# A change to a kernel

A Trainium2 kernel in Tile. Each change is traced through the code before it is run; then its result is given, and at the end why.

## The inputs

From the reference program:

~~~python
kernel_name = 'mk_conv_preact_d4_conv_nhwc128_35ac63'
~~~

The reference program's inputs, by name, type and shape:

~~~text
x: float32 [4, 56, 56, 128]
L0_conv_wq: float32 [128, 128]
L0_conv_bq: float32 [128]
L0_conv_wk: float32 [128, 128]
L0_conv_bk: float32 [128]
L0_conv_wv: float32 [128, 128]
L0_conv_bv: float32 [128]
L0_conv_wo: float32 [128, 128]
L0_conv_bo: float32 [128]
L0_conv_w1: float32 [128, 512]
L0_conv_b1: float32 [512]
L0_conv_w2: float32 [512, 128]
L0_conv_b2: float32 [128]
L0_conv_g1: float32 [128]
L0_conv_be1: float32 [128]
L0_conv_g2: float32 [128]
L0_conv_be2: float32 [128]
L1_conv_We: float32 [128, 256]
L1_conv_be: float32 [128]
L1_conv_Wn: float32 [128, 256]
L1_conv_bn: float32 [128]
L2_conv_wK: float32 [2, 1, 32, 16, 16, 2]
L2_conv_wKs: float32 [32, 1]
L2_conv_bKs: float32 [32]
L2_conv_wQ: float32 [2, 1, 32, 16, 16, 2]
L2_conv_wQs: float32 [32, 1]
L2_conv_bQs: float32 [32]
L2_conv_wV: float32 [2, 1, 32, 16, 16, 2]
L2_conv_wVs: float32 [32, 1]
L2_conv_bVs: float32 [32]
L2_conv_wP: float32 [2, 32, 1, 32, 32, 2]
L2_conv_wPs: float32 [1, 32]
L2_conv_bPs: float32 [1]
L2_conv_wM0: float32 [2, 1, 1, 32, 32, 2]
L2_conv_wM0s: float32 [1, 1]
L2_conv_bM0s: float32 [1]
L2_conv_wM1: float32 [2, 1, 1, 32, 32, 2]
L2_conv_wM1s: float32 [1, 1]
L2_conv_bM1s: float32 [1]
L2_conv_norm_g: float32 [6]
L2_conv_norm_b: float32 [6]
L3_conv_W: float32 [128, 128, 3, 1]
L3_conv_b: float32 [128]
~~~

## The kernel

This version passes the check below. Parts that the changes do not touch are left out, as marked.

~~~python
import functools
import math
from contextlib import ExitStack
import numpy as np
import concourse.bacc as bacc
import concourse.bass as bass
import concourse.tile as tile
from concourse import mybir
from concourse.bass_utils import run_bass_kernel_spmd
F32 = mybir.dt.float32
AF = mybir.ActivationFunctionType
ALU = mybir.AluOpType
AX = mybir.AxisListType
PSUM = bass.MemoryType.PSUM
DRAM = bass.MemoryType.DRAM
P = 128
B = 4
HH = 56
# ... lines 19 to 59 left out
def pack(arrays):
    rest, parts, places = {}, {}, {}
    for n, a in arrays.items():
        p = pack_of(n)
        if p is None:
            rest[n] = a
            continue
        flat = a.reshape(len(a), -1)
        c = sum(f.shape[1] for f in parts.setdefault(p, []))
        parts[p].append(np.pad(flat, ((0, P - len(a)), (0, 0))))
        places.setdefault(p, []).append((n, a.shape, c))
    return {**rest, **{"pack_" + p: np.concatenate(f, 1) for p, f in parts.items()}}, places
# ... lines 72 to 151 left out
def layer_norm(k, pool, psum, src, dst, g, be):
    nc = k.nc
    for j0 in range(0, NBLK, 4):
# ... lines 155 to 167 left out
        for q, j in enumerate(js):
# ... lines 169 to 171 left out
            nc.scalar.activation(dst[:, blk(j)], dst[:, blk(j)], AF.Identity, bias=be)
def evac(k, i, out, ps, bias):
    if i % 2:
        k.nc.scalar.activation(out, ps, AF.Identity, bias=bias)
# ... lines 176 to 182 left out
def window_attention(k, w, xw, xf):
    nc, tc = k.nc, k.tc
    scale = 1.0 / math.sqrt(32.0)
    with ExitStack() as es:
        big = es.enter_context(tc.tile_pool(name="w_big", bufs=1))
        wk = es.enter_context(tc.tile_pool(name="w_wk", bufs=2))
# ... lines 189 to 209 left out
        for p0 in range(0, NPAIR, 4):
# ... lines 211 to 222 left out
            nc.vector.tensor_reduce(red, smf, AX.X, ALU.max)
            nc.gpsimd.tensor_sub(smf, smf, bc(red, 2, T2))
            nc.scalar.activation(smf, smf, AF.Exp, scale=scale)
            den = wk.tile([T2, 16], F32, tag="den", name="w_den")
            nc.vector.tensor_reduce(den, smf, AX.X, ALU.add)
# ... lines 228 to 248 left out
def fast_windows(k, w, xw, xf, mr, shift, beside, Q, K, V, h1, inverse):
    nc, tc = k.nc, k.tc
    scale = 1.0 / math.sqrt(32.0)
    heads = [slice(32 * h, 32 * h + 32) for h in range(4)]
    halves = [slice(0, 64), slice(64, P)]
    N = 8 * WIN
# ... lines 255 to 258 left out
    with ExitStack() as es:
        big = es.enter_context(tc.tile_pool(name="w_big", bufs=1))
        wk = es.enter_context(tc.tile_pool(name="w_wk", bufs=2))
# ... lines 262 to 283 left out
        turns = 0
        def bank():
            nonlocal turns
            if source:
                return source[0]()
            turns += late
            if turns % 2:
# ... lines 291 to 294 left out
        def norm(g):
            out, x = fixed[g % BUFS][0][:, :N], xw[:, g * N:(g + 1) * N]
            if g < 2:
                nc.scalar.activation(out, x, AF.Identity, bias=shift, scale=mr[:, 1:2])
            else:
                apply_norm(k, out, x, mr)
        def project(g):
# ... lines 302 to 311 left out
            nc.scalar.activation(kT[:, :N], pk[:, :N], AF.Identity, bias=w.bk)
# ... lines 313 to 315 left out
        def score(g):
# ... lines 317 to 324 left out
            nc.scalar.activation(pT[:, :16 * WIN].rearrange("p (a n) -> p a n", a=2), ss[:, :, :8 * WIN], AF.Exp,
                                 scale=scale, bias=k.wkeys)
# ... lines 327 to 369 left out
        def root(i):
            nc.scalar.activation(inverse[:, i, :], roots[i][:, :N], AF.Sqrt, scale=1024.0, bias=eps)
# ... lines 372 to 380 left out
        def attended(g):
            nonlocal chunk
            b = group(g)
            for dst, wt, bias in ((Q, w.fq, w.fbq), (K, w.fk, w.fbk)):
                pm = bank()
                nc.tensor.matmul(pm[:, :N], wt, h1[:, b], start=True, stop=True)
                nc.scalar.activation(dst[:, b], pm[:, :N], AF.Identity, bias=bias)
# ... lines 388 to 399 left out
        def step(root):
            nonlocal root_next
            if begun and (root or not root_next):
                root_next = next(steps, None) == "root"
# ... lines 404 to 424 left out
        while not root_next and next(steps, "end") not in ("root", "end"):
# ... lines 426 to 430 left out
        for _ in steps:
            pass
    rest = [((attended, 2),), ((divide, 3),)] + [((attended, g), (divide, g + 1)) for g in range(3, 7)]
    rest.append(((attended, 7),))
    def finish(n):
        for stage, g in rest[n]:
            stage(g)
    def use(banks):
        source.append(banks)
        return finish, len(rest)
    return use
def global_attention(k, w, xf):
    nc, tc = k.nc, k.tc
    scale = 1.0 / math.sqrt(32.0)
    with ExitStack() as es:
        big = es.enter_context(tc.tile_pool(name="a_big", bufs=1))
        wk = es.enter_context(tc.tile_pool(name="a_wk", bufs=3))
# ... lines 448 to 474 left out
        for p in range(2):
            rows = slice(0, 97)
            for c in range(NKC):
                cs = slice(c * KC, (c + 1) * KC)
                for j in range(NBLK):
                    for i in range(2):
                        pm = psum.tile([P, 512], F32, tag="mm", name="a_p1")
                        nc.tensor.matmul(pm[:KC, :NB], qa[rows, p, i, cs], ka[rows, p, blk(j)], start=True, stop=True)
                        nc.vector.tensor_reduce(mx7[:, c, i, j:j + 1], pm[:KC, :NB], AX.X, ALU.max)
            mx = wk.tile([KC, NKC, 2], F32, name="a_mx")
            nc.vector.tensor_reduce(mx, mx7, AX.X, ALU.max)
# ... lines 486 to 493 left out
            for j in range(NBLK):
                po = psum.tile([P, 512], F32, tag="acc", name="a_po")
                for c in range(NKC):
# ... lines 497 to 501 left out
                    nc.scalar.activation(pT, ss[:, :, :NB], AF.Exp, scale=scale)
# ... lines 503 to 506 left out
                for i in range(2):
# ... lines 508 to 511 left out
                    nc.scalar.activation(oT[o, blk(j)], oT[o, blk(j)], AF.Identity, bias=w.bv[o])
# ... lines 513 to 523 left out
def fast_layer(k, w, xw, xf, x1, st, beside, mr, shift):
    nc, tc = k.nc, k.tc
    scale = 1.0 / math.sqrt(32.0)
    heads = [slice(32 * h, 32 * h + 32) for h in range(4)]
    half = (slice(0, 64), slice(64, 128))
    with ExitStack() as es:
# ... lines 530 to 537 left out
        wk = es.enter_context(tc.tile_pool(name="f_wk", bufs=2))
# ... lines 539 to 542 left out
        blocks = [Env() for _ in range(NBLK)]
        queue, ready = [], []
# ... lines 545 to 584 left out
        def values(room):
            while ready and room > 0:
                j, c, part = ready.pop(0)
                if room == 1 and part == WHOLE:
                    part = slice(0, NB // 2)
                    ready.insert(0, (j, c, slice(NB // 2, NB)))
# ... lines 591 to 593 left out
        def remainder(j):
# ... lines 595 to 599 left out
            nc.scalar.activation(blocks[j].p24, ss[:, 0:2, :NB], AF.Exp, scale=scale)
        def finish(j, left=None):
# ... lines 602 to 616 left out
            def rest():
# ... lines 618 to 621 left out
            if j == NBLK - 1:
                return rest
            rest()
# ... lines 625 to 631 left out
        def deviation(i0, m, n):
# ... lines 633 to 636 left out
            nc.scalar.activation(r, pm[:32 * m, n, :NB], AF.Sqrt, scale=1024.0, bias=eps[:32 * m])
# ... lines 638 to 645 left out
        N = 8 * WIN
        parts = [slice(wi * N, (wi + 1) * N) for wi in range(8)]
        made = {}
        def hidden(wi):
            hT = made[wi] = ring[:, 4 * (wi % 2):4 * (wi % 2) + 4, :N]
            for f in range(4):
                nc.tensor.matmul(pm[:, f, :N], w.f1[:, f * P:(f + 1) * P], oT[:, parts[wi]], start=True, stop=True)
# ... lines 653 to 661 left out
        def result(wi):
            ts, hT = parts[wi], made.pop(wi)
# ... lines 664 to 682 left out
        with tc.manual_schedule(engines={mybir.EngineType.PE, mybir.EngineType.Activation, mybir.EngineType.DVE}):
            t, special, n_bank = 0, 0, 0
            def scores(n):
# ... lines 686 to 694 left out
                nc.scalar.activation(ring[:, slot:slot + m, :], ss[:, :m, :NB], AF.Exp, scale=scale)
# ... lines 696 to 704 left out
            for n in range(n_rest):
# ... lines 706 to 708 left out
                ready.extend(queue)
                queue.clear()
            turn = 0
            while t < 96 * NBLK:
                scores(0)
                scores(1)
                room = ROOM[turn % 4] + (len(ready) > 3)
# ... lines 716 to 721 left out
                ready.extend(queue)
                queue.clear()
                if special < NBLK and t >= 96 * special + 7 and (not special or hasattr(blocks[special - 1], "raw")):
# ... lines 725 to 730 left out
                    if not j:
                        ready.append((0, 24, WHOLE))
                    else:
                        started = hasattr(blocks[j], "po")
                        finish(j - 1, j if started else None)
                        if not started:
                            ready.append((j, 24, WHOLE))
# ... lines 738 to 740 left out
            while ready:
# ... lines 742 to 781 left out
        for i, (n, bias) in enumerate((("bvo", w.bo), ("fbq", w.bq), ("fbk", w.bk), ("fbv", w.bv))):
# ... lines 783 to 792 left out
def norm_steps(k, x, b, wk, psum):
# ... lines 794 to 814 left out
    for o in (slice(0, 4 * NB), slice(4 * NB, TOK)):
        nc.scalar.activation(sq[:, o], x[:, o], AF.Square, bias=t[:, 0:1], scale=mr[:, 1:2])
    k.squares[b] = sq
    yield
def input_norms(k, x, pool, wk, psum, weights):
# ... lines 820 to 834 left out
    def longest(b):
        for n in range(NBLK * b // 4, (NBLK * b + NBLK) // 4):
            nc.vector.tensor_reduce(tops[:, n:n + 1], banks.pop(n)[:, :NB], AX.X, ALU.max)
    ps = psum.tile([1, 2, 2, 2, P], F32, tag="z_p", name="z_p", bufs=1)
    def fill(n):
        for _ in range(n):
# ... lines 841 to 843 left out
    work = weights(ps)
    for _ in range(NBLK + 1):
        next(steps[0])
    for b in range(1, B):
        for n in range(NBLK + 1):
            next(steps[b])
            if n in (1, 4):
                next(steps[b - 1])
# ... lines 852 to 854 left out
            if n == 5 and b == 3:
                next(work)
# ... lines 857 to 860 left out
    next(steps[3])
    products(2)
    longest(2)
    next(steps[3])
    next(work)
    next(work)
# ... lines 867 to 869 left out
    nc.vector.tensor_reduce(top, tops, AX.X, ALU.max)
# ... lines 871 to 873 left out
    next(work)
    nc.vector.tensor_reduce(k.longest, pt[0:1, :P], AX.X, ALU.max)
    fill(4)
def score_bounds(k, w, bounds, wk, ps, limits=(76.0, 64.0)):
# ... lines 878 to 890 left out
        for i, (wt, bias) in enumerate(((w.wq, w.bq), (w.wk, w.bk))):
# ... lines 892 to 904 left out
    for layer in range(2):
        norm = wk.tile([1, 2, 2, 4], F32, name="z_norm%d" % layer, bufs=1)
        both, limit = bounds[layer]
        nc.vector.tensor_reduce(norm, both.rearrange("p i a (h d) -> p i a h d", h=4), AX.X, ALU.add)
        bounds[layer] = norm, limit
    yield
def scores_are_small(k, bounds, pool, wk):
# ... lines 912 to 921 left out
    nc.vector.tensor_reduce(top, most.rearrange("p a h -> p (a h)"), AX.X, ALU.max)
# ... lines 923 to 925 left out
def mlp(k, w, xf, xw, x1, st):
    nc, tc = k.nc, k.tc
    N = 8 * WIN
    with ExitStack() as es:
        big = es.enter_context(tc.tile_pool(name="m_big", bufs=1))
        wk = es.enter_context(tc.tile_pool(name="m_wk", bufs=2))
        psum = es.enter_context(tc.tile_pool(name="m_ps", bufs=2, space=PSUM))
        y = big.tile([P, TOK], F32, name="m_y")
        parts = [slice(wi * N, (wi + 1) * N) for wi in range(8)]
        def hidden(ts):
            hT = wk.tile([P, 4, N], F32, name="m_hT")
            for f in range(4):
                ph = psum.tile([P, 512], F32, tag="mm", name="m_ph", bufs=4)
                nc.tensor.matmul(ph[:, :N], w.f1[:, f * P:(f + 1) * P], y[:, ts], start=True, stop=True)
                nc.scalar.activation(hT[:, f, :], ph[:, :N], AF.Gelu, bias=w.fb1[:, f:f + 1])
            return hT
        es.enter_context(tc.manual_schedule(engines={mybir.EngineType.PE, mybir.EngineType.Activation,
                                                     mybir.EngineType.DVE}))
        squares, roots = {}, {}
        root = wk.tile([P, 1], F32, name="m_root")
        nc.scalar.activation(root, k.eps, AF.Sqrt)
        def central(wi):
            pc = psum.tile([P, 512], F32, tag="mm", name="m_pc", bufs=4)
            yb = y[:, parts[wi]]
            nc.tensor.matmul(pc[:, :N], k.centre, xf[:, parts[wi]], start=True, stop=True)
            squares[wi] = wk.tile([P, N], F32, name="m_sq", bufs=3)
            if wi < 4:
                nc.scalar.activation(squares[wi], pc[:, :N], AF.Square)
                nc.vector.tensor_copy(yb, pc[:, :N])
            else:
                nc.scalar.copy(yb, pc[:, :N])
                nc.gpsimd.tensor_mul(squares[wi], yb, yb)
        def deviation(wi):
            pv = psum.tile([P, 512], F32, tag="v", name="m_pv")
            nc.tensor.matmul(pv[:, :N], k.ones_c, squares.pop(wi), start=True, stop=True)
            roots[wi] = wk.tile([P, N], F32, name="m_r", bufs=8)
            nc.scalar.activation(roots[wi], pv[:, :N], AF.Sqrt, bias=k.eps)
        def divide(wi):
            if wi < 8:
                r = roots.pop(wi)
                nc.vector.reciprocal(r, r)
                nc.vector.tensor_mul(y[:, parts[wi]], y[:, parts[wi]], r)
        for n in range(10):
            if n < 8:
                central(n)
            if 1 <= n < 5:
                deviation(n - 1)
            elif n > 5:
                deviation(n - 2)
            if n == 3:
                divide(0)
        divide(1)
        divide(2)
        def image_rows(wi, i0, i1):
            r0 = (7 * wi + 3 + i0) % HH
            return x1[:, r0:r0 + i1 - i0, :]
        def statistics(wi):
            for i0, i1 in (((0, 7),) if wi < 7 else ((0, 4), (4, 7))):
                nc.vector.bn_stats(st[:, wi + (i0 > 0), :], image_rows(wi, i0, i1).rearrange("p l n -> p (l n)"))
        def windows(t):
            return t.rearrange("p (w i j) -> p w i j", w=8, i=7)
        ahead = hidden(parts[0])
        for wi, ts in enumerate(parts):
            hT = ahead
            if wi < 7:
                ahead = hidden(parts[wi + 1])
            else:
                nc.scalar.activation(root, k.eps, AF.Sqrt)
            po = psum.tile([P, 512], F32, tag="acc", name="m_po")
            for f in range(4):
                nc.tensor.matmul(po[:, :N], w.w2[:, f, :], hT[:, f, :], start=(f == 0), stop=(f == 3))
            divide(wi + 3)
            if wi < 7:
                nc.vector.scalar_tensor_tensor(xf[:, ts], po[:, :N], w.b2, xf[:, ts], ALU.add, ALU.add)
                if wi:
                    statistics(wi - 1)
                add, a, x = nc.gpsimd.tensor_add, windows(xf[:, ts]), windows(xw[:, ts])
            else:
                nc.vector.scalar_tensor_tensor(xf[:, ts], xf[:, ts], w.b2, xw[:, ts], ALU.add, ALU.add)
                statistics(6)
                add, a, x = nc.vector.tensor_add, windows(xf[:, ts]), windows(po[:, :N])
            for i0, i1 in (((0, 7),) if wi < 7 else ((0, 4), (4, 7))):
                rows = image_rows(wi, i0, i1)
                add(rows[:, :, 3:52].rearrange("p i (w j) -> p w i j", w=7), a[:, 0:7, i0:i1, :], x[:, 0:7, i0:i1, :])
# ... lines 1010 to 1016 stand in the diff
    M = HH // 4
    quarters = [slice(32 * q, 32 * q + 32) for q in range(4)]
    with ExitStack() as es:
        big = es.enter_context(tc.tile_pool(name="e_big", bufs=1))
        wk = es.enter_context(tc.tile_pool(name="e_wk", bufs=2))
        psum = es.enter_context(tc.tile_pool(name="e_ps", bufs=1, space=PSUM))
        def bank():
            return psum.tile([P, 512], F32, tag="mm", name="e_mm")
        xg = big.tile([P, TOK], F32, name="e_xg")
        shift = wk.tile([P, 1], F32, name="e_shift", bufs=1)
        ready = {}
        def normed(j):
            if j < 2:
                apply_norm(k, xg[:, blk(j)], xf[:, blk(j)], mr)
            elif j < NBLK:
                nc.scalar.activation(xg[:, blk(j)], xf[:, blk(j)], AF.Identity, bias=shift, scale=mr[:, 1:2])
        def project(j):
            if j >= NBLK:
                return
            pa = [psum.tile([P, 512], F32, name="e_pa", bufs=4) for r in range(4)]
            pc = psum.tile([P, 512], F32, tag="e_pc", name="e_pc", bufs=2)
            def first(r):
                nc.tensor.matmul(pa[r][:, :NB], w.W1[:, r, :], xg[:, blk(j)], start=True, stop=True)
            first(0)
            xm = xg[:, blk(j)].rearrange("p (l m) -> p l m", l=8)
            for r, o in enumerate(quarters):
                for q in range(4):
                    nc.tensor.matmul(pc[quarters[q], 8 * M * r:8 * M * (r + 1)].rearrange("p (l m) -> p l m", l=8),
                                     w.nW2[:, o], xm[:, :, M * q:M * (q + 1)], start=True, stop=True)
            for r in range(1, 4):
                first(r)
            c = wk.tile([P, 4, 8, M], F32, name="e_c")
            a = wk.tile([P, 4, NB], F32, name="e_a")
            ready[j] = pc, pa, c, a
        def evacuate(j, part):
            if j >= NBLK:
                return
            pc, pa, c, a = ready[j]
            for r in range(2 * part, 2 * part + 2):
                nc.scalar.activation(a[:, r, :], pa[r][:, :NB], AF.Identity, bias=w.be[:, r:r + 1])
                if r == 0:
                    nc.scalar.copy(c.rearrange("p r l m -> p (r l m)"), pc[:, :NB])
            if part == 1:
                nc.scalar.activation(xf[:, blk(j)], xf[:, blk(j)], AF.Identity, bias=w.bn)
        def terms(j, m, t, r0, r1, e):
            pc, _, c, a = ready[j]
            if e == "d":
                c = pc[:, :NB].rearrange("p (r l m) -> p r l m", r=4, l=8)
            cm = bc(c[:, r0:r1, :, m], 3, HH)
            am = a[:, r0:r1, :].rearrange("p r (l n) -> p r l n", l=8)
            if e == "d":
                nc.vector.tensor_tensor(t, am, cm, ALU.max)
            else:
# ... lines 1070 to 1075 stand in the diff
        def begun(j):
            po = psum.tile([P, 512], F32, tag="mm", name="e_po")
            nc.tensor.matmul(po[:, :NB], w.Wn[:, 0, :], xg[:, blk(j)], start=True, stop=False)
            return po
        def output(j, sums, po=None):
            if po is None:
                po = begun(j)
            nc.tensor.matmul(po[:, :NB], w.Wn[:, 1, :], sums, start=False, stop=True)
            return po
        def finish(j, po):
            nc.vector.scalar_tensor_tensor(xf[:, blk(j)], po[:, :NB], w.nbn, xf[:, blk(j)], ALU.max, ALU.add)
        with tc.manual_schedule(engines={mybir.EngineType.PE, mybir.EngineType.Activation, mybir.EngineType.DVE}):
            idle = psum.tile([P, 512], F32, tag="e_pc", name="e_idle", bufs=2)
            def fill(n):
                for _ in range(n):
                    nc.tensor.matmul(idle[:, :3 * P], k.ident, bc(k.ones, 1, 3), start=True, stop=True)
            mr = group_norm_factors(k, wk, bank, st, fill)
            nc.vector.tensor_scalar(shift, mr[:, 0:1], mr[:, 1:2], -1.0, ALU.mult, ALU.mult)
            for j in range(2):
                normed(j)
            project(0)
            for part in range(2):
                evacuate(0, part)
            project(1)
            last = po = None
# ... lines 1101 to 1113 stand in the diff
                             [g for g, e in enumerate(turns) if e == "d"][:3] + [turns.index("p")]}
                    for r in range(4):
                        for g, t in early.items():
                            terms(j, ms[g], t[:, r:r + 1], r, r + 1, turns[g])
                for g, e in enumerate(turns):
# ... lines 1119 to 1131 stand in the diff
                                             start=(g == 0), stop=(g == len(turns) - 1))
                    if g == 3 and po is not None:
                        finish(j - 2, po)
                    if g == 5:
                        evacuate(j + 1, 0)
                    if g == 7:
                        evacuate(j + 1, 1)
                    if g == 10:
                        normed(j + 2)
                    if g == 6 and end:
                        po = output(*last)
                    if g == 9 and end:
                        finish(j - 1, po)
                    if g == 11:
                        for r in range(4):
                            nc.tensor.matmul(acc[quarters[r], :NB].rearrange("p (l n) -> p l n", l=8), w.S[:, 1, :],
                                             bc(rest[:, r, :], 2, HH), start=False, stop=False)
# ... lines 1149 to 1157 stand in the diff
                    idle = psum.tile([P, 512], F32, tag="e_pc", name="e_idle", bufs=2)
                    fill(2)
                if last and not end:
                    po = output(*last)
                project(j + 2)
                last = j, sums
            po = output(*last, po)
            fill(2)
            finish(NBLK - 1, po)
def edge_weights(k, w, pool):
    for n, t in (("nW2", w.W2), ("nbn", w.bn)):
        r = pool.tile(list(t.shape), F32, name="e_" + n)
        k.nc.vector.tensor_scalar_mul(r, t, -1.0)
        setattr(w, n, r)
def l1_host(i):
    We, Wn = i["L1_conv_We"], i["L1_conv_Wn"]
    W1 = np.broadcast_to(We[:, :P].T.reshape(P, 4, 1, 32), (P, 4, 4, 32)).reshape(P, 4, P)
    S = np.tile(np.eye(32, dtype=np.float32), (4, 1))
    return {
        "w1_W1": W1, "w1_W2": We[:, P:].T, "w1_be": np.tile(i["L1_conv_be"].reshape(4, 32).T, (4, 1)),
        "w1_Wn": Wn.T.reshape(2, P, P).transpose(1, 0, 2), "w1_bn": i["L1_conv_bn"].reshape(P, 1),
        "w1_S": np.stack((S, -S), 1),
    }
NPIX = 56 * 128
ND = 28 * 64
RS = np.r_[0:14, 40:56]
RR = np.r_[0:14, 42:56]
C_BLOCKS_S = ((0, 1, 0), (1, 9, 1), (9, 16, 1))
C_BLOCKS_R = ((16, 24, 0), (24, 32, 0), (32, 33, 1))
ORDER = np.array([[16 * (i // 8) + 8 * half + i % 8 for i in range(h2, 16, 2) for half in range(2)] for h2 in range(2)])
def l2_constants():
    f = np.float32
    c = {}
    w, col, h = np.arange(128), np.arange(33), np.arange(56)
    a = 2 * np.pi * np.outer(w, col) / 128
    c["fw"] = np.stack([np.cos(a), -np.sin(a)], 1)
    def fh(freqs, scale):
        t = 2 * np.pi * np.outer(h, freqs) / 56
        x = [np.concatenate([np.cos(t), -np.sin(t)], 1), np.concatenate([np.sin(t), np.cos(t)], 1)]
        n = len(freqs)
        ix = [np.concatenate([-m[:, n:], m[:, :n]], 1) for m in x]
        return np.stack([np.stack(x, 1), np.stack(ix, 1)], 1) * scale
    def pad(m):
        return np.concatenate([m, np.zeros(m.shape[:-1] + (64 - m.shape[-1],))], -1)
    s = math.sqrt(ND) / NPIX
    r = np.arange(28)
    neg = np.zeros((28, 28))
    neg[r, -r % 28] = 1
    sym = np.zeros((64, 64))
    sym[:28, :28] = (np.eye(28) + neg) / 2
    sym[28:56, 28:56] = (np.eye(28) - neg) / 2
    def stacked(m):
        o = np.zeros((2, 64) + m.shape[2:])
        o[:, :56] = np.moveaxis(m, 1, 0)
        return o.reshape((P,) + m.shape[2:])
    c["fs"] = np.stack([stacked(pad(fh(RS, v)).transpose(0, 2, 1, 3).reshape(56, 2, P))
                        for v in (s, s * math.sqrt(2))], 1)
    fr = [stacked(pad(fh(RR, v))[:, 0]) for v in (s * math.sqrt(2), s)]
    c["fr"] = np.stack([fr[0], fr[1] @ sym], 1)
    v = fh(np.arange(56), 1.0 / NPIX)
    c["fx"] = stacked(v[:, 0])
    c["fv"] = np.concatenate([v, np.zeros((8,) + v.shape[1:]), v, np.zeros((8,) + v.shape[1:])])
    t = 2 * np.pi * np.outer(np.arange(56), h) / 56
    c["gh"] = np.stack([np.concatenate([np.cos(t), -np.sin(t)]), np.concatenate([np.sin(t), np.cos(t)])], 1)
    a = 2 * np.pi * np.outer(np.arange(32), w) / 128
    ck = np.where(np.arange(32) == 0, 1.0, 2.0)[:, None]
    c["gw"] = np.concatenate([np.stack([ck * np.cos(a), -ck * np.sin(a)], 1)] * 4)
    c["gv"] = np.concatenate([np.stack([ck ** 0.5 * np.cos(a), -ck ** 0.5 * np.sin(a)], 1)] * 4)
    m = np.zeros((2, 64, 4))
    for ri in range(2):
        for n, r in enumerate(RS):
            m[:, 30 * ri + n] = (2 * (0 < r < 14), r not in (40, 41), 0 < r < 14, 0.5)
            if r == 42:
                m[:, 30 * ri + n] = (ri == 0, 1, 1, 1)
    c["qm"] = m.reshape(P, 4)
    m = np.zeros((2, 4, 16, 5))
    for ri in range(2):
        for n, r in enumerate((12, 13, 40, 41)):
            m[ri, n, :] = (r < 14, 0, r >= 40, 1, 2 * ri - 1)
            m[ri, n, 0, 0] *= 2
# ... lines 1238 to 1240 left out
def l2_host(i):
# ... lines 1242 to 1265 left out
    at = [list(RS).index(r) for r in (12, 13, 40, 41)]
    other = at[2:] + at[:2]
    apart = np.zeros((2, 4, 16, 2, 2, 2, HEADS), f)
    for x, rows in enumerate((at, other)):
# ... lines 1270 to 1306 left out
    w["ms"] = every(np.concatenate([g[n].ravel() for n in ("wM0s", "bM0s", "wM1s", "bM1s")]))
    return {"w2_" + n: v for n, v in w.items()}
def normed_images(k, w, st, b, wk, bank, xp, xad, xat):
    nc = k.nc
    def tiny(name):
        return wk.tile([P, HH], F32, name="s_" + name, bufs=1)
# ... lines 1313 to 1347 left out
    nc.scalar.activation(t1, var, AF.Sqrt, bias=k.eps)
# ... lines 1349 to 1371 left out
    def normed():
        for t in range(0, HH, 14):
            if b == B - 1:
                nc.scalar.activation(x[:, t:t + 14, :], x[:, t:t + 14, :], AF.Identity, bias=t1, scale=mr[:, 1:2])
# ... lines 1376 to 1385 left out
    nc.scalar.activation(d, d, AF.Sqrt, bias=k.eps)
# ... lines 1387 to 1395 left out
    wk, psum = pools
# ... lines 1397 to 1410 left out
    wk, psum = pools
# ... lines 1412 to 1441 left out
def spectra(k, w, st, xat, images, bulk):
# ... lines 1443 to 1446 left out
    with ExitStack() as es:
        wk = es.enter_context(tc.tile_pool(name="s_wk", bufs=2))
# ... lines 1449 to 1457 left out
        def fill(n):
            for _ in range(n):
                nc.tensor.matmul(idle[:, :3 * P], k.ident, bc(k.ones, 1, 3), start=True, stop=True)
        def go_on(n):
            for _ in range(n):
                next(norm, None)
        for n in range(4):
            next(first[0])
# ... lines 1466 to 1469 left out
        for b in range(B):
            for n, _ in enumerate(sample_spectra(k, st, b, (wk, psum), zs.pop(b))):
                go_on(4 if b == 0 and n < 7 else 2 if b and n > 8 else 1)
                if b < B - 1 and n in (2, 5, 7, 9):
                    next(first[b + 1])
# ... lines 1475 to 1500 left out
def score_weights(nc, pool, qk, qkr, qks, m, out):
    for x in range(2):
# ... lines 1503 to 1510 left out
        if qk.shape[3] > 1:
            s = pool.tile([P, HEADS], F32, tag="s", name="q_skip")
            nc.gpsimd.tensor_scalar_mul(s, qks[:, x], m[:, 1:2])
            rest = qk[:, x, 0, 1:, :]
            nc.gpsimd.tensor_add(rest, rest, bc(s, 1, rest.shape[1]))
# ... lines 1516 to 1529 left out
def attention_weights(k, I, w, st):
    nc, tc = k.nc, k.tc
    g, g4 = st.g, st.g4
    with ExitStack() as es:
        big = es.enter_context(tc.tile_pool(name="q_big", bufs=1))
        wk = es.enter_context(tc.tile_pool(name="q_wk", bufs=2))
        psum = es.enter_context(tc.tile_pool(name="q_ps", bufs=2, space=PSUM))
        T = big.tile([P, B, 64], F32, name="q_T")
# ... lines 1538 to 1547 left out
        at = st.AT.rearrange("p (i f) b t -> p b i f t", f=2)
# ... lines 1549 to 1561 left out
        def make(bp, c, n, b2):
# ... lines 1563 to 1571 left out
            elif n:
# ... lines 1573 to 1603 left out
        def softmax(bp, bank, less, scale, ends=((0, 1),)):
            red, den = {}, {}
            for i in range(2):
                red[i] = st.atp.tile([P, 16], F32, tag="red", name="q_red", bufs=2)
                nc.vector.tensor_reduce(red[i], sc[:, 2 * bp + i], AX.X, ALU.max)
                less(sc[:, 2 * bp + i], sc[:, 2 * bp + i], bc(red[i], 2, HH))
                nc.scalar.activation(sc[:, 2 * bp + i], sc[:, 2 * bp + i], AF.Exp, scale=1.0 / math.sqrt(ND))
                yield
            for end in ends:
                for i in end:
                    den[i] = st.atp.tile([P, 16], F32, tag="den", name="q_den", bufs=2)
                    nc.vector.tensor_reduce(den[i], sc[:, 2 * bp + i], AX.X, ALU.add)
                    nc.vector.reciprocal(den[i], den[i])
                    scale(sc[:, 2 * bp + i], sc[:, 2 * bp + i], bc(den[i], 2, HH))
                    yield
                for i in end:
                    b = 2 * bp + i
                    for i0 in range(0, 8, 4):
# ... lines 1622 to 1626 left out
                        nc.scalar.copy(at[:, b, i0:i0 + 4], pt[:112].rearrange("p i (f t) -> p i f t", f=2))
# ... lines 1628 to 1631 left out
        for _ in range(4):
# ... lines 1633 to 1635 left out
        for n, item in enumerate(seq):
# ... lines 1637 to 1647 left out
            if n >= 3 and between and (item[0] == 0 or n % 4 == 2 and n > 38) and next(between[0], 0) == 0:
                between.pop(0)
        for steps in between:
            for _ in steps:
                pass
    return functools.partial(softmax, 1)
def attend(k, I, w, st, dd, xat, xm, softmax, beside, psum):
    nc, tc = k.nc, k.tc
    with ExitStack() as es:
        mk = es.enter_context(tc.tile_pool(name="x_wk", bufs=1))
        wk = es.enter_context(tc.tile_pool(name="u_wk", bufs=2))
# ... lines 1659 to 1665 left out
        turns = [(g, n, bp) for g in range(4) for n in (1, 2, 0) for bp in range(2)]
        ds, ready, taken = {}, {}, [0]
        def prepare(turn):
            if turn == len(turns):
                return
            g, n, bp = turns[turn]
# ... lines 1672 to 1691 left out
            ready[turn] = x, px
# ... lines 1693 to 1703 left out
        def fill(n):
            for _ in range(n):
# ... lines 1706 to 1708 left out
        for turn, (g, n, bp) in enumerate(turns):
            cs = slice(8 * g, 8 * g + 8)
            x, px = ready.pop(turn)
            po = psum.tile([P, 512], F32, tag="b", name="u_po")
            left = 16
            for i in range(2):
                for h0, m, e in (shares if turn else first)[left < 16]:
# ... lines 1716 to 1729 left out
                    for step in steps.get((turn, left), ()):
                        next(step)
# ... lines 1732 to 1735 left out
                if left == 8:
                    prepare(turn + 1)
                    if turn > 2:
                        next(mixing, None)
                    if turn > 3:
                        next(beside, None)
# ... lines 1742 to 1745 left out
            elif n == 2:
                nc.scalar.activation(re, pc, AF.Copy, scale=-1.0)
            else:
                late = [(re, re, pc), (im, im, pc)]
        for add in late:
            nc.vector.tensor_add(*add)
def mix_images(k, I, w, st, wk, bank, xat, xm):
    nc = k.nc
    halves = (slice(0, HH), slice(64, 64 + HH))
    parts = [(bp, w0) for bp in range(2) for w0 in range(0, P, 16)]
    loaded = {}
    def load(u):
        if u < len(parts):
            bp, w0 = parts[u]
# ... lines 1760 to 1805 left out
    for u, (bp, w0) in enumerate(parts):
# ... lines 1807 to 1820 left out
CONV_WEIGHTS = ("M0", "M0rev", "M1", "M1rev", "ms", "nb")
def conv_weights(k, w, pool):
    nc = k.nc
    def times(out, x, f):
        nc.scalar.activation(out, x, AF.Identity, scale=f)
    def plus(out, x, y):
        nc.scalar.activation(out, x, AF.Identity, bias=y)
# ... lines 1828 to 1836 left out
    for m, rev in ((w.M0, w.M0rev), (w.M1, w.M1rev)):
        plus(m[:, 0, 0:1], m[:, 0, 0:1], rev[:, 0:1])
        nc.scalar.activation(m[:, 1, 0:1], rev[:, 1:2], AF.Identity, bias=m[:, 1, 0:1], scale=-1.0)
# ... lines 1840 to 1843 left out
    times(w.bg, w.nb[:, 2:3], w.ms[:, 0:1])
    plus(w.bg, w.bg, w.nb[:, 3:4])
    plus(w.bg, w.bg, w.ms[:, 1:2])
    yield
    plus(w.bo, w.nb[:, 1:2], w.nb[:, 5:6])
    times(w.nms, w.ms[:, 2:3], -1.0)
    times(w.g12, w.ng[:, 1:2], w.ng[:, 2:3])
    times(w.g12m, w.g12, w.ms[:, 0:1])
# ... lines 1852 to 1865 left out
    def add(self, engine, cost, run, after=(), takes=(), gives=(), lag=0.0, table=None):
        op = Env()
        op.engine, op.cost, op.run, op.after, op.lag, op.table = engine, cost, run, list(after), lag, table
# ... lines 1869 to 1897 left out
def half_sample(k, w, st, plan, b, half, whole, pools, rows, x2d, xm):
    nc = k.nc
    wk, bank, banks = pools.wk, pools.bank, pools.banks
    T, G = HH // 2, HH // 8
# ... lines 1902 to 1904 left out
    count = [0]
    def buf(n):
        count[0] += 1
        return n, me + (count[0],)
    def tile_of(shape, tag):
        return wk.tile(shape, F32, tag=tag, name="o_" + tag, bufs=plan.buffers.get(tag, 6))
    def slots(x, i):
        return x.rearrange("p (g s) h -> p s g h", s=4)[:, 2 * i:2 * i + 2]
    def op(engine, cost, after=(), takes=(), gives=(), **kw):
        return lambda run: plan.add(engine, cost, run, after, takes, gives, **kw)
    def padded(name, t, after):
        @op("POOL", 0.4, after, [t])
        def clear():
            V[name] = x = tile_of([P, T, 64], "t")
            nc.gpsimd.memset(x[:, :, HH:], 0.0)
        return clear
    def over_h(y, name, after, d, v):
        @op("PE", 2.2, after, [d, v])
        def run():
            V[name] = pv = banks()
            V.v = tile_of([P, G, 112], "v")
# ... lines 1926 to 1944 left out
    def over_w(src, after, gives=()):
        d, z = buf("d"), buf("z")
        @op("PE", 3.2, after, [d, z])
        def run():
            V.w = ps = banks()
            V.z = tile_of([P, T // 2, 2, 32], "z")
# ... lines 1951 to 1958 left out
    def weighted(m, after, z, y, dc=None):
        muls, t = [], [buf("t0"), buf("t1")]
        prev = after
        for x in range(2):
            d = buf("d")
            def product(x=x):
                V["p%d" % x] = pd = banks()
                V["t%d" % x] = tile_of([112, T, 32], "t%d" % x)
# ... lines 1967 to 1972 left out
            def mul(x=x):
# ... lines 1974 to 1976 left out
                if dc is not None and x == 0:
                    V[dc] = tile_of([1, T], "dc")
# ... lines 1979 to 1981 left out
        def total():
            V.y = tile_of([112, T, 32], "y")
# ... lines 1984 to 1988 left out
    def sums(name, lhsT, src, n, after, gives):
# ... lines 1990 to 1997 left out
        def reduce():
            V[name] = tile_of([P, G], name)
            nc.vector.tensor_reduce(V[name], L.ps[:, :G * n].rearrange("p (g x) -> p g x", g=G), AX.X, ALU.add)
# ... lines 2001 to 2009 left out
    def everywhere(src, n, after, outs):
# ... lines 2011 to 2018 left out
        def copies():
            ps = L.ps[:, :4 * n * G].rearrange("p (s x g) -> p s x g", s=4, x=n)
            for i, (name, gain) in enumerate(outs):
                V[name] = tile_of([P, T], name)
# ... lines 2023 to 2030 left out
    def squares(src, after, sq):
        ops = []
        for i in range(2):
            def run(i=i):
                if i == 0:
                    V.sq = tile_of([P, T, HH], "sq")
# ... lines 2037 to 2042 left out
    def load_a():
        V.a = tile_of([P, T, HH], "a")
# ... lines 2045 to 2059 left out
        def add(i=i):
# ... lines 2061 to 2064 left out
    def squares_of_att(i):
        if i == 0:
            V.sq = tile_of([P, T, HH], "sq")
# ... lines 2068 to 2076 left out
    def roots():
        V.r = tile_of([P, 2, G], "r")
        nc.scalar.activation(V.r[:, 0], V.s1, AF.Sqrt, bias=k.eps)
        nc.scalar.activation(V.r[:, 1], V.s1, AF.Sqrt, bias=w.eps2, scale=w.c1)
    @op("DVE", 0.4, [roots])
    def inverses():
        nc.vector.reciprocal(V.r, V.r)
        V.e = tile_of([P, G], "e")
# ... lines 2085 to 2110 left out
    if not half:
        @op("SP", 0.5, [var] + rows.before_x, [("x", b)], lag=6.0)
        def load_x():
            whole.x = pools.x().tile([P, HH + 2, HH], F32, tag="x", name="o_x")
            whole.gs, whole.nl, whole.na = (tile_of(s, n) for s, n in (([P, 8, 6], "gs"), ([P, HH], "nl"),
# ... lines 2116 to 2125 left out
    def constant():
        nc.scalar.activation(xh(), xh(), AF.Identity, bias=w.bo)
# ... lines 2128 to 2144 left out
    def spread_copy():
        V.dcs = tile_of([P, G], "dcs")
# ... lines 2147 to 2157 left out
    for i in range(2):
        def add3(i=i):
            for u in range(2):
                nc.vector.scalar_tensor_tensor(slots(V.a, i)[:, u], slots(V.g[:, :, :HH], i)[:, u], w.ms[:, 2:3],
# ... lines 2162 to 2185 left out
    def sums_a():
        nc.vector.tensor_reduce(whole.nl[:, t0:t0 + T], xh(), AX.X, ALU.add)
    @op("DVE", 3.0, whole.done[-2:])
    def sums_l():
        nc.vector.tensor_reduce(whole.na[:, half], xh().rearrange("p l a -> p a l"), AX.X, ALU.add)
    whole.sums = (whole.sums if half else []) + [sums_a, sums_l]
def last_layer(k, w, plan, b, whole, pools, out):
    nc = k.nc
    wk, bank, banks = pools.wk, pools.bank, pools.banks
    V = Env()
    count = [0]
    def buf(n):
        count[0] += 1
        return n, (b, count[0])
    def tile_of(shape, tag):
        return wk.tile(shape, F32, tag=tag, name="o_" + tag, bufs=plan.buffers.get(tag, 2))
    def op(engine, cost, after=(), takes=(), gives=(), **kw):
# ... lines 2203 to 2207 left out
    def aggregate():
        V.mv = tile_of([P, 2], "mv")
# ... lines 2210 to 2215 left out
    def deviations():
        f = tile_of([P, 8], "lf")
# ... lines 2218 to 2229 left out
    def scale():
        nc.vector.reciprocal(V.r, V.r)
        V.wr = tile_of([P, 3, P], "wr")
# ... lines 2233 to 2241 left out
    @op("DVE", 1.2, [scale, over_l], (), [b3])
    def offsets():
# ... lines 2244 to 2247 left out
        V.nl = tile_of([P, HH + 2], "nlp")
# ... lines 2249 to 2251 left out
        V.na = tile_of([P, 3, HH], "nap")
# ... lines 2253 to 2263 left out
    def rows():
        V.s12 = tile_of([P, 2, HH], "s12")
# ... lines 2266 to 2268 left out
    for i, (j, n) in enumerate(pieces):
        d, o = buf("d"), buf("o")
        def spread(i=i, j=j, n=n):
            V["o%d" % i] = x = tile_of([P, 16, HH], "o")[:, :n]
            nc.gpsimd.tensor_add(x, bc(V.s12[:, 0, j:j + n], 2, HH), bc(V.s12[:, 1, :], 1, n))
        def convolve(i=i, j=j, n=n):
            V["d%d" % i] = pd = banks()
            for u in range(n // 8):
                for t in range(3):
                    at = (j + 8 * u + t) * HH
                    nc.tensor.matmul(pd[:, u, :NB], V.wr[:, t, :], flat()[:, at:at + NB], start=(t == 0), stop=(t == 2))
        def add(i=i, n=n):
            o2 = V["o%d" % i].rearrange("p (u l) a -> p u (l a)", l=8)
            nc.vector.tensor_add(o2, o2, V["d%d" % i][:, :n // 8, :NB])
        def relu(i=i):
            nc.scalar.activation(V["o%d" % i], V["o%d" % i], AF.Relu)
# ... lines 2285 to 2289 left out
        p2 = plan.add("PE", 0.3 * n, convolve, [scale] + whole.done, [d])
# ... lines 2291 to 2294 left out
def attended_rows(k, st, plan, bp, pools):
    nc = k.nc
    T = HH // 2
# ... lines 2298 to 2301 left out
    for c0 in range(0, 32, 8):
# ... lines 2303 to 2314 left out
        for b, half in units:
            def copy_rows(b=b, half=half, c0=c0, L=L, dve=dve):
                o = rows.y[b, half][:, :, c0:c0 + 8].rearrange("p t c -> p c t")
                at = 64 * (b % 2) + T * half
                (nc.vector.tensor_copy if dve else nc.scalar.copy)(o, L.pt[:112, :, at:at + T])
# ... lines 2320 to 2353 left out
def outputs(k, w, st, ys, x2d, xm, out, psum):
    tc = k.tc
    with ExitStack() as es:
        pools = Env()
        pools.wk = es.enter_context(tc.tile_pool(name="o_wk", bufs=2))
        opened, taken = [], [0]
        def filled(t, out):
            for _ in range(plan.idle):
# ... lines 2362 to 2385 left out
        wholes = [Env() for _ in range(B)]
# ... lines 2387 to 2417 left out
def build(k, packs, I, out):
    nc, tc = k.nc, k.tc
    with ExitStack() as es:
# ... lines 2421 to 2438 left out
        with tc.tile_pool(name="w01", bufs=1) as wp, tc.tile_pool(name="io", bufs=1) as io:
            with ExitStack() as pre:
                xs = pre.enter_context(tc.tile_pool(name="i_x", bufs=B - 1))
                x = [xw] + [xs.tile([P, TOK], F32, name="i_x") for _ in range(B - 1)]
# ... lines 2443 to 2457 left out
                def weights(ps):
                    steps = score_bounds(k, w0, bounds, wk, ps)
                    next(steps)
                    added = attention_bias(k, w0, wp)
                    yield
                    next(steps)
# ... lines 2464 to 2494 left out
            with small.Else():
# ... lines 2496 to 2499 left out
                with tc.tile_pool(name="n_x", bufs=2) as xs, tc.tile_pool(name="n_ps", bufs=2, space=PSUM) as psum:
                    for b in range(B - 1):
                        xp = xs.tile([P, HH, HH], F32, name="n_x")
                        nc.sync.dma_start(xp, x2d[b])
                        for _ in normed_images(k, w2, st, b, io, lambda: psum.tile([P, 512], F32, name="n_ps"), xp,
# ... lines 2505 to 2522 left out
        with tc.tile_pool(name="xh", bufs=1) as xp:
# ... lines 2524 to 2549 left out
        w2.slot = es.enter_context(tc.tile_pool(name="slot", bufs=1)).tile([P, 4, P], F32, name="slot")
# ... lines 2551 to 2570 left out
~~~

## The check

Each version is built for the chip and then run in the instruction-level simulator with its race detector on. The run must end, and the outputs must be finite and agree with the reference within bounds. A version can fail by a data race, a semaphore race, a deadlock, NaN or inf, wrong values, a read of memory that it has not written, or a refusal by the build. The simulator fills memory that was never written with NaN and refuses most reads of bytes that still belong to an earlier tile. Tile gives a tile its slot at its first write; tiles of one tag take their slots in the order in which the code first writes them, while other ready work may be reordered; a deadlock over slots is found when the kernel is built. The race detector takes semaphore waits and drains, with what follows from them, as order. Queue order serves between TensorE's matmuls and transposes, except in the row-tile case below; on another engine it does not order a compute instruction's write after an earlier compute instruction's read, whatever the distance. It also counts as data races, when nothing orders them, two engines on one PSUM bank and 32-partition quadrant, reads included; two matmuls from different row tiles of one tiling mode into one bank and quadrant; and two Pool instructions in which different Q7 cores both read or both write the same 16 partitions, the cores being counted from each operand's start partition. A wait on an engine's compute instruction covers its earlier compute instructions. Most reads of SBUF or PSUM bytes last written under another tensor's name are refused, padding included.

## Change 1, to the kernel above

~~~diff
--- before.py
+++ after.py
@@ -1010,7 +1010,7 @@
                 add(rows[:, :, 52:56], a[:, 7, i0:i1, 0:4], x[:, 7, i0:i1, 0:4])
                 add(rows[:, :, 0:3], a[:, 7, i0:i1, 4:7], x[:, 7, i0:i1, 4:7])
         statistics(7)
-EDGE_TURNS, EDGE_END = "ddpddpsdpdpddp", "ddpddpdpdpdddd"
+EDGE_TURNS, EDGE_END = "ddpddpdpdpsddp", "ddpddpdpdphddd"
 def edge_layer(k, w, x1, st):
     nc, tc = k.nc, k.tc
     xf = x1.rearrange("p l n -> p (l n)")
@@ -1070,6 +1070,18 @@
                 nc.gpsimd.tensor_sub(t, am, cm)
                 tf = t.rearrange("p r l n -> p (r l n)")
                 nc.scalar.activation(tf, tf, AF.Relu)
+        def singles(j, m):
+            t = tile_of("a", 2)
+            yield t
+            _, _, c, a = ready[j]
+            less = wk.tile([P, 2, 8], F32, name="e_less")
+            nc.scalar.activation(less, c[:, 0:2, :, m], AF.Identity, scale=-1.0)
+            for r in range(2):
+                for l in range(8):
+                    if l % 4 == 0:
+                        yield
+                    nc.scalar.activation(t[:, r, l, :], a[:, r, HH * l:HH * (l + 1)], AF.Relu, bias=less[:, r, l:l + 1])
+            yield
         def tile_of(e, n=4):
             return wk.tile([P, n, 8, HH], F32, tag="e_%s%d" % (e, n), name="e_t" + e,
                            bufs=2 if n < 4 else 7 if e == "d" else 4)
@@ -1101,13 +1113,15 @@
             for j in range(NBLK):
                 end = j == NBLK - 1
                 turns = EDGE_END if end else EDGE_TURNS
-                nd, ns = turns.count("d"), turns.count("s")
+                nd, ns, nh = turns.count("d"), turns.count("s"), turns.count("h")
                 acc = psum.tile([P, 512], F32, name="e_acc")
                 rest = wk.tile([P, 4, 8], F32, name="e_rest")
-                at, ms = {"d": 0, "p": nd + ns, "s": nd}, []
+                at, ms = {"d": 0, "p": nd + ns + nh, "s": nd, "h": nd}, []
                 for e in turns:
                     ms.append(at[e])
                     at[e] += 1
+                work = singles(j, nd)
+                single = next(work)
                 early = {}
                 if j == 0:
                     early = {g: tile_of(turns[g]) for g in
@@ -1119,13 +1133,15 @@
                     m = ms[g]
                     if g in early:
                         parts = [(early[g], 0)]
-                    elif e == "s":
-                        parts = [(tile_of("d", 2), 0), (tile_of("p", 2), 2)]
-                        for t, r in parts:
-                            terms(j, m, t, r, r + 2, "p" if r else "d")
+                    elif e in "sh":
+                        e = "p" if e == "s" else "d"
+                        parts = [(single, 0), (tile_of(e, 2), 2)]
+                        terms(j, m, parts[1][0], 2, 4, e)
                     else:
                         parts = [(tile_of(e), 0)]
                         terms(j, m, parts[0][0], 0, 4, e)
+                    if e == "p" and g < 9:
+                        next(work)
                     for t, r0 in parts:
                         for r in range(t.shape[1]):
                             nc.tensor.matmul(acc[quarters[r0 + r], :NB], w.S[:, 0, :], t[:, r].rearrange("p l n -> p (l n)"),
@@ -1149,9 +1165,11 @@
                         if end:
                             po = begun(j)
                     if g == 8:
-                        if ns:
-                            nc.vector.tensor_reduce(rest[:, 0:2], ready[j][2][:, 0:2, :, 0:nd + 1], AX.X, ALU.add)
-                        nc.vector.tensor_reduce(rest[:, 2 if ns else 0:4], ready[j][2][:, 2 if ns else 0:4, :, 0:nd], AX.X, ALU.add)
+                        if nh:
+                            nc.vector.tensor_reduce(rest[:, 0:2], ready[j][2][:, 0:2, :, 0:nd], AX.X, ALU.add)
+                            nc.vector.tensor_reduce(rest[:, 2:4], ready[j][2][:, 2:4, :, 0:nd + 1], AX.X, ALU.add)
+                        else:
+                            nc.vector.tensor_reduce(rest, ready[j][2][:, :, :, 0:nd], AX.X, ALU.add)
                 sums = wk.tile([P, NB], F32, name="e_sums")
                 nc.scalar.copy(sums, acc[:, :NB])
                 if end:
~~~

### Trace

1. The diff, hunk by hunk.
 - Hunk 1 replaces the strings `EDGE_TURNS` and `EDGE_END`; the latter gains an `h`.
 - Hunk 2 adds the generator `singles(j, m)`. It uses a new tile of tag `e_a2` with shape [P, 2, 8, HH], a new tile `e_less` [P, 2, 8], and ScalarE activations with a per-partition bias.
 - Hunk 3 adds `nh`, extends the `at` offsets, creates `work = singles(j, nd)` and takes `single = next(work)`.
 - Hunk 4 makes the `s` and `h` turns use `single` for quarters 0 and 1 and one half tile (`e_p2` or `e_d2`) for quarters 2 and 3. It also adds `if e == "p" and g < 9: next(work)`.
 - Hunk 5 rearranges the `tensor_reduce` into `rest` by `nh`.

2. Strings and indices. `M = HH // 4` is 14.
 - The new `EDGE_TURNS` by position is 0 d, 1 d, 2 p, 3 d, 4 d, 5 p, 6 d, 7 p, 8 d, 9 p, 10 s, 11 d, 12 d, 13 p. That gives nd=8, five p, ns=1 and nh=0, 14 in total.
 - The new `EDGE_END` is 0 d, 1 d, 2 p, 3 d, 4 d, 5 p, 6 d, 7 p, 8 d, 9 p, 10 h, 11 d, 12 d, 13 d. That gives nd=9, four p and nh=1, 14 in total.
 - Columns: in a usual block d takes 0..7, s takes 8 and p takes 9..13. In the last block d takes 0..8, h takes 9 and p takes 10..13. Each m is used once, so the partition of the columns closes.

3. Arithmetic. Is the compensation `rest` right?
 - A d term is `max(a, c)` with c made from `nW2`, the negated weights, so the missing part is −c. The matmul with `w.S[:, 1, :]`, which is −S, subtracts `rest` copied over HH.
 - A p term is `tensor_sub(t, am, cm)` followed by Relu, and needs no compensation.
 - A single is Relu(a + less) with `less` = −c, again direct.
 - In a usual block, s uses singles for quarters 0 and 1 and p for 2 and 3. All four `rest` quarters sum columns 0..7, as `0:nd` says.
 - In the last block, quarters 2 and 3 of h are d terms, so `rest[:, 2:4]` sums `0:nd + 1`, columns 0..9, while `rest[:, 0:2]` sums columns 0..8. The formula agrees.

4. Operand legality of the new activations.
 - `less[:, r, l:l + 1]` is a [P, 1] fp32 operand in SBUF. Input `a[:, r, HH * l:HH * (l + 1)]` and output `t[:, r, l, :]` are both 56 fp32 wide in SBUF.
 - The Trainium skill on ScalarE states `func(scale * in + bias)`, with bias allowed as a per-partition pointer.
 - `less` is written by an activation with scale −1.0 from `c[:, 0:2, :, m]`, whose shape [P, 2, 8] matches. `c` is filled in `evacuate(j, 0)` by `nc.scalar.copy`.
 - These closes concern legality only.

5. Who writes `single` before its first read? The generator is stepped by hand. Its suspension points, in order, are:
 - Y0, `yield t`;
 - Y1, at r=0, l=0, before that activation, after `less` is written;
 - Y2, at r=0, l=4, after t[:, 0, 0..3] are written;
 - Y3, at r=1, l=0, after t[:, 0, 4..7] are written;
 - Y4, at r=1, l=4, after t[:, 1, 0..3] are written;
 - Y5, the trailing `yield`, after t[:, 1, 4..7] are written.
 `single = next(work)` reaches Y0. Five more calls are therefore needed before all 16 rows exist.

6. How many calls are made? The only printed one inside the turn loop is `if e == "p" and g < 9: next(work)`.
 - Block 0 has p at g=2, 5, 7, 9 and 13. The condition holds at 2, 5 and 7. At 9 it fails because 9 < 9 is false.
 - Could the early tiles of j=0 alter the count? `early` holds g=0, 1, 3 and 2. The call stands after the if/elif/else, so g=2 still makes it once. The early `terms` loop makes none.
 - Could the s turn make one? There `e = "p"` is assigned, but g is 10, so `g < 9` fails.
 - A middle block such as j=3 gives g=2, 5 and 7 again. The last block has p at 2, 5, 7 and 9, so three again, and its h sets `e = "d"`.
 Three calls take the generator to Y3 and no further.

7. Could an unseen line make up the other two calls? The loop from `for g, e in enumerate(turns):` to the `sums` copy is printed without a gap: the hunk at 1119, then the lines from `start=(g == 0)` to the `g == 11` matmuls, then the hunk at 1149. No further `next(work)` or loop over `work` is there. `work` is rebound at the next j, so the old generator is dropped with its last two stages unrun.

8. What does the reader do at g=10? `parts = [(single, 0), (tile_of(e, 2), 2)]`, then `for r in range(t.shape[1])` runs r=0 and r=1 for `single`.
 - The r=0 matmul reads t[:, 0], 448 columns, all written by Y3.
 - The r=1 matmul into `acc[quarters[1], :NB]` reads t[:, 1], bytes 1792 to 3583 of each partition of the tile. No instruction of this tile writes them.
 - The tile gets its slot at the r=0 write, so the slot exists and the read is issued. No semaphore can help, since there is no producer to wait for.

9. What do those bytes hold? Tag `e_a2` has `bufs=2`, and block 0 takes a first slot. `e_wk` is opened after earlier pools such as those of `fast_layer`. If this space was theirs, the bytes still carry another tile's data and the read is refused. If never touched, they carry the NaN fill and the read is of unwritten memory. The address is not derivable from the printed lines. Either way it is a read of bytes the tile never had written. The later blocks repeat it, since quarter 1 of either slot is never written.

10. Remaining places, briefly.
 - Slot order: tile `e_a2` of block j+2 is first written on ScalarE at its g=5 step, after TensorE's reads of block j at g=10 in program order. No cycle appears in the printed queues.
 - Is h's read of `pc` at g=10 in the last block still ahead of the bank's reuse? The `idle` tile of tag `e_pc` is created after the turn loop, so the order in the text keeps the read first.
 - SBUF growth is two buffers of 3584 bytes for `e_a2` plus a small `e_less`, about 7 KiB per partition. The total cannot be formed because other live pools are left out.

11. Weighing. Columns, compensation and operand rules hold. The count of `next(work)` does not: three calls against five needed, in every block and on every schedule. The first consequence is the TensorE read of `single[:, 1]` at g=10 of block 0. The forecast is a refused read of unwritten or stale bytes. NaN surfacing is the lesser alternative if the simulator lets the fill through, and a space refusal is a remote one.

Verdict before the run: it reads memory that it has not written, or goes out of bounds (chance of passing: 3 in 100).

### Result

The version read memory that it had not written, or went out of bounds.

~~~text
RuntimeError: Attempt to read data for sbuf tensor e_ta_3458 (id: 177) accessed memory that's potentially conflicting with
  - f_va_386 (line 533, 
~~~

## Trying a fix

Steps 5, 6 and 8 hold the fault: three calls stop at Y3, so quarter 1 of the tile that the message calls `e_ta_3458` is unwritten. The conflict with `f_va_386`, allocated at line 533, settles step 9 for stale bytes. All rows must be written within three calls.

~~~diff
--- before.py
+++ after.py
@@ -1079,5 +1079,5 @@
             for r in range(2):
                 for l in range(8):
-                    if l % 4 == 0:
+                    if l == 0:
                         yield
                     nc.scalar.activation(t[:, r, l, :], a[:, r, HH * l:HH * (l + 1)], AF.Relu, bias=less[:, r, l:l + 1])
~~~

The three calls at g=2, 5 and 7 now write `less`, the eight rows of quarter 0 and the eight rows of quarter 1, in every block, ahead of the matmuls at g=10. No tile is added, so the space total stays as built. The columns and `rest` agree by the code. Moving eight activations forward makes no visible slot cycle; a fault hidden behind the refused read is the remaining risk. Chance of passing: 93 in 100.

The patched version passed the check.

The pass confirms that filling all 16 rows before g=10 removes the refused read; the patched version was not run on a chip. It cures the fault, and gives up the four-row pacing for two groups of eight. "All rows must be written within three calls" is too strong: with the yields left as they were, five calls made before the matmuls at g=10 would also do. "Moving eight activations forward" is false: four move from g=7 to g=5, and the eight of quarter 1 are newly issued.

## Why change 1 failed

The deciding rule is the check's: most reads of bytes that still belong to an earlier tile are refused. Before the change, `terms` filled both half tiles of the `s` turn just ahead of the matmuls that read them, so no count of calls stood between them.

By the code a chip would be harmed too: no instruction produces those operands, so the matmul would add leftover data to quarter 1 of `acc` (not run).

The trace in hindsight. Steps 5, 6 and 8 decided it, and their counts hold. Step 9 left open whether the bytes were stale or untouched; the message settles it as stale, consistent with the step's pointer to the pools of `fast_layer`. Step 10 could not form the space total because other pools are left out; the run reached execution, so the build had room. Its doubts about slot order and `pc` were closed from printed lines, and the patched version, which keeps the `pc` lines and the first write of `single` at g=5, passed the check.

To carry over. When a tile is filled by a generator advanced from a loop, count the `next` calls before the tile's first full read against the yields, noting whether each yield stands before or after the writes it paces.
